# A change to a kernel

A Trainium2 kernel in raw Bass. Each change is traced through the code before it is run; then its result is given, and at the end why.

## The inputs

From the reference program:

~~~python
kernel_name = 'mk_xattn_ffn_d4_seqx_r8_16f22b'
~~~

The reference program's inputs, by name, type and shape:

~~~text
x: float32 [32, 128, 128]
ctx_1024: float32 [32, 128, 128]
mask_BxS2_ff1: float32 [32, 128]
mask_1x1xSxS2_bk0: bool [1, 1, 128, 128]
L0_xattn_Wq: float32 [128, 128]
L0_xattn_bq: float32 [128]
L0_xattn_Wk: float32 [128, 128]
L0_xattn_bk: float32 [128]
L0_xattn_Wv: float32 [128, 128]
L0_xattn_bv: float32 [128]
L0_xattn_Wo: float32 [128, 128]
L0_xattn_bo: float32 [128]
L0_ffn_gate_W: float32 [8, 128]
L0_ffn_expert_W: float32 [8, 128, 128]
L0_ffn_out_W: float32 [128, 128]
L1_xattn_wq: float32 [128, 128]
L1_xattn_wk: float32 [128, 128]
L1_xattn_wv: float32 [128, 128]
L1_xattn_ln_gamma: float32 [128]
L1_xattn_ln_beta: float32 [128]
L1_xattn_dense_w: float32 [128, 128]
L1_xattn_dense_b: float32 [128]
L1_ffn_Wg: float32 [8, 128]
L1_ffn_W1: float32 [8, 128, 512]
L1_ffn_b1: float32 [8, 512]
L1_ffn_W2: float32 [8, 512, 128]
L1_ffn_b2: float32 [8, 128]
L2_xattn_W_q: float32 [128, 128]
L2_xattn_b_q: float32 [128]
L2_xattn_W_k: float32 [128, 128]
L2_xattn_b_k: float32 [128]
L2_xattn_W_v: float32 [128, 128]
L2_xattn_b_v: float32 [128]
L2_xattn_W_o: float32 [128, 128]
L2_xattn_b_o: float32 [128]
L2_ffn_centroid: float32 [8, 128]
L2_ffn_Wg: float32 [8, 128, 342]
L2_ffn_bg: float32 [8, 342]
L2_ffn_W1: float32 [8, 128, 342]
L2_ffn_b1: float32 [8, 342]
L2_ffn_W2: float32 [8, 342, 128]
L2_ffn_b2: float32 [8, 128]
L3_xattn_Wq: float32 [1024, 128]
L3_xattn_bq: float32 [1024]
L3_xattn_Wk: float32 [1024, 128]
L3_xattn_bk: float32 [1024]
L3_xattn_Wv: float32 [1024, 128]
L3_xattn_bv: float32 [1024]
L3_xattn_Wo: float32 [128, 1024]
L3_xattn_bo: float32 [128]
L3_ffn_gate_w: float32 [8, 128]
L3_ffn_We: float32 [8, 128, 128]
~~~

## The kernel

This version passes the check below. Parts that the changes do not touch are left out, as marked.

~~~python
from contextlib import ExitStack
import concourse.bass as bass
from concourse import mybir
F32 = mybir.dt.float32
BF16 = mybir.dt.bfloat16
U8 = mybir.dt.uint8
I32 = mybir.dt.int32
ALU = mybir.AluOpType
ACT = mybir.ActivationFunctionType
AX = mybir.AxisListType
P = 128
B = 32
# ... lines 13 to 19 left out
NEG = -3.38e38
def ds(start, n):
    return bass.ds(start, n)
class Arena:
    def __init__(self, tensor, words):
        self.tensor, self.words, self.at, self.held = tensor, words, 0, words
    def restart(self):
        self.at = 0
# ... lines 28 to 43 left out
    def shaped(self, piece, shape, n, dtype):
# ... lines 45 to 48 left out
        sizes = {f"a{i}": s for i, s in enumerate(shape)}
        return piece if len(shape) == 1 else piece.rearrange(f"p ({names}) -> p {names}", **sizes)
def program(nc, t, out):
    ctx = ExitStack()
    with ctx:
        def sb(name, shape, dtype=F32):
            return ctx.enter_context(nc.sbuf_tensor(name, shape, dtype))
        def sem(name):
            return ctx.enter_context(nc.semaphore(name))
        x = sb("x", [P, B, P])
        mean = sb("mean", [P, B])
        var_eps = sb("var_eps", [P, B])
        rstd = sb("rstd", [P, B])
        ident = sb("ident", [P, P])
# ... lines 63 to 72 stand in the diff
        gates = {l: sb(f"gate{l}", [P, E]) for l in range(4)}
        expert0 = sb("expert0", [P, 2, P])
        outw0 = sb("outw0", [P, P])
        folded = sb("folded", [P, 2, P])[:]
        we3 = sb("we3", [P, E, P])[:]
        iota_i = sb("iota_i", [P, 64], mybir.dt.int32)[:]
        wide = sb("wide", [P, 8704])[:]
        earlier = sb("earlier", [P, E * E])
        choice_w = sb("choice_w", [P, 3, B])
        ARENA = 33 * 1024
        arena = Arena(sb("arena", [P, ARENA]), ARENA)
        pair = ctx.enter_context(nc.psum_tensor("pair", [P, 1024], F32))
        quad = ctx.enter_context(nc.psum_tensor("quad", [P, 2048], F32))
# ... lines 86 to 89 left out
        x_in = [sem(f"x_in{i}") for i in range(4)]
        ww_in = sem("ww_in")
        x_out = sem("x_out")
# ... lines 93 to 99 stand in the diff
        cols_in = sem("cols_in")
        first_ctx = []
        def barrier(eng, phase):
# ... lines 103 to 114 left out
        def mask_banks(pe, banks, masks):
            for r in range(2):
                rows = slice(64 * r, 64 * r + 64)
                for c in range(2):
# ... lines 119 to 124 stand in the diff
                    group(2 * i + u, u, False)
            for u in range(2):
                group(groups - 2 + u, u, u == 1)
        def load_sync(sp):
            def tokens(i):
                part = slice(i * XL * G, (i + 1) * XL * G)
                sp.dma_start(x[:, part, :], t["x"][part].rearrange("b s d -> s b d")).then_inc(x_in[i], 16)
            def attention_weights(l):
                for n in "kqvo":
                    sp.dma_start(aw[l][n][:], t[f"w{n}{l}"]).then_inc(w_in[l], 16)
                for i, n in ((0, "q"), (1, "k"), (3, "v")):
                    sp.dma_start(acol[l][:, i:i + 1], t[f"b{n}{l}"].rearrange("(p a) -> p a", a=1)).then_inc(w_in[l], 16)
                row = t[f"bo{l}"].rearrange("(a n) -> a n", a=1)
                sp.dma_start(arow[l][:], row.broadcast_to([P, P])).then_inc(w_in[l], 16)
            tokens(0)
            attention_weights(0)
            first_ctx[0](sp)
            for i in range(1, 4):
                tokens(i)
# ... lines 144 to 152 stand in the diff
            sp.dma_start(gates[1][:], t["gate1"]).then_inc(fw_in[1], 16)
            sp.dma_start(wide[:, 0:4096], t["w1_1"]).then_inc(fw_in[1], 16)
            sp.dma_start(wide[:, 4096:8192], t["w2_1"]).then_inc(fw_in[1], 16)
# ... lines 156 to 158 left out
        def keep_where(pool, m, base, step, rows):
            pool.affine_select(out=m, in_=m, compare_op=ALU.is_ge, fill=NEG, base=base,
                               pattern=[[step, P]], channel_multiplier=rows)
        def load_pool(pool):
            pool.memset(neg_half[:], -0.5)
# ... lines 164 to 173 stand in the diff
                                   pattern=[[-1, P]], channel_multiplier=1)
# ... lines 175 to 189 stand in the diff
                pool.memset(m, 0.0)
            pool.drain()
            keep_where(pool, causal, 0, -1, 1)
            keep_where(pool, causal_other, 64, -1, 1)
            keep_where(pool, causal_lower, -64, -1, 1)
# ... lines 195 to 198 left out
            pool.tensor_copy(causal_other[64:128, :], causal_lower[64:128, :])
# ... lines 200 to 211 left out
        bn0 = sb("bn0", [P, G, 6])
        agg0 = sb("agg0", [P, G, 2])
# ... lines 214 to 221 left out
        def scale_bias(dve, l):
            dve.wait_ge(w_in[l], 16 * w_loads[l])
            return dve.tensor_scalar(acol[l][:, 2:3], acol[l][:, 0:1], float(DH) ** -0.5, None, ALU.mult)
        def load_dve(dve):
# ... lines 226 to 236 stand in the diff
        REGION = B * P
        FILL, FILLS = 12, (E * REGION + E * P) // (12 * P)
        UNIT = 2 * G
# ... lines 240 to 254 left out
        where_i = arena.hold([2, B]).bitcast(I32)
        number = arena.hold([B]).bitcast(I32)
        def across(row):
            return row.unsqueeze(1).broadcast_to([P, UNIT, E])
        def along(col):
            return col.unsqueeze(2).broadcast_to([P, UNIT, E])
# ... lines 261 to 266 left out
        def distances(dve, g, logits):
            half = d2[:, (g % 2) * G:(g % 2) * G + G, :]
            return dve.scalar_tensor_tensor(out=half, in0=logits.rearrange("p (b e) -> p b e", b=G), scalar=-2.0,
                                            in1=c2.unsqueeze(1).broadcast_to([P, G, E]), op0=ALU.mult, op1=ALU.add)
# ... lines 271 to 280 left out
        def choose_first(dve, k):
            mine = slice(k * UNIT, k * UNIT + UNIT)
# ... lines 283 to 293 left out
        def choose_second(dve, k):
            mine = slice(k * UNIT, k * UNIT + UNIT)
# ... lines 296 to 319 left out
        def find_rows(dve, k):
            mine = slice(k * UNIT, k * UNIT + UNIT)
# ... lines 322 to 335 left out
                                        xr[:, n, :], None).then_inc(routed, 16)
        def small_heads(l, phase):
            s = twin_sems("heads8", (
# ... lines 339 to 345 stand in the diff
            qT = [arena.take([W]) for _ in range(2)]
            kf = [arena.take([G, P]) for _ in range(2)]
            kv = [arena.take([G, 4, P]) for _ in range(2)]
# ... lines 349 to 367 left out
            T, O, M = quad, bank[6], bank[7]
# ... lines 369 to 373 left out
            N = NG * G
            def strip(r):
                return slice(32 * r, 32 * r + 32)
            def halves(m):
                return fours[m % 3], fours[(m + 1) % 3]
            def bank_of(m, r):
                return halves(m)[r // 2][:, 512 * (r % 2):512 * (r % 2) + 512]
            def m_order():
# ... lines 382 to 384 left out
                for n in range(N):
# ... lines 386 to 388 left out
                    if j == 0 and routes(g):
                        yield "rows", g - 2
                    if n + 1 < N:
# ... lines 392 to 401 left out
            m_emptied = {"turn": s["xnT_ready"], "mt": s["mts_ready"], "q": s["q_evac"], "v": s["v_evac"],
                         "k": s["k_evac"], "out": s["x_done"]}
            if l == 2:
                m_emptied["rows"] = s["rt_copied"]
# ... lines 406 to 434 left out
            def tensor(pe):
                def turn_rows(g):
                    pe.wait_ge(s["xr_ready"], g + 1)
                    dst = m_take(pe, ("rows", g))
# ... lines 439 to 467 left out
                def output(g):
                    pe.wait_ge(s["o_free"], G * g + G)
# ... lines 470 to 472 left out
                    mm.then_inc(s["o_ready"], 1)
                def scores(m):
                    g, j = divmod(m, G)
                    if j == 0:
                        pe.wait_ge(s["q_evac"], g + 1)
# ... lines 478 to 491 stand in the diff
                                       start=False, stop=True, skip_group_check=True)
                    mm.then_inc(s["s_ready"], 1)
                def turn_max(m):
                    pe.wait_ge(s["mhl_ready"], m + 1)
                    dst = m_take(pe, ("mt", m))
                    pe.transpose(dst[:, 0:64].bitcast(BF16), mhl[m % 2], identb[:]).then_inc(s["mt_ready"], 1)
                def turned(n):
                    g, j = divmod(n, G)
                    if n == 0:
# ... lines 501 to 509 stand in the diff
                                      qT[g % 2][strip(r), j * P:(j + 1) * P], start=False, stop=False,
                                      skip_group_check=True)
                    pe.wait_ge(s["mts_ready"], n + 1)
                    for a in range(4):
                        for r in range(4):
                            mm = pe.matmul(bank_of(n, r)[:, a * P:(a + 1) * P], chooser[strip(r), a, :],
                                           mts[n % 2][strip(r), :], start=False, stop=True, skip_group_check=True)
                    mm.then_inc(s["st_ready"], 1)
                def attend(m):
# ... lines 519 to 522 left out
                    if m >= 1:
                        pe.wait_ge(s["o_free"], m)
                    for k, lhs in enumerate((lambda h: values[g % 2][:, j, h, :], lambda h: ones_cols[:, h % 4, :])):
                        for a in range(4):
                            for c in range(4):
                                h = 4 * c + a
                                mm = pe.matmul(O[strip(c), k * P:(k + 1) * P], lhs(h), probs[m % 2][:, h, :],
                                               start=(a == 0), stop=(a == 3), skip_group_check=True)
# ... lines 531 to 535 left out
                    mm.then_inc(s["pv_ready"], 1)
                pe.wait_ge(w_in[l], 16 * w_loads[l])
                pe.wait_ge(consts_in, 1)
# ... lines 539 to 545 left out
                project_k(0, T[:, 0:512])
                project_k(1, T[:, 512:1024])
                turn(0)
                project_q(0, T[:, 1024:1536])
                project_v(0, T[:, 1536:2048])
                turn(1)
                pe.wait_ge(s["marks_ready"], 1)
                for m in range(2):
                    scores(m)
                pe.wait_ge(s["cvec_ready"], 1)
                turn_max(0)
                for n in range(N):
                    g, j = divmod(n, G)
                    turned(n)
                    if j == 3 and g + 2 < NG:
# ... lines 561 to 572 stand in the diff
                        output(g - 1)
                    if j == 2 and g + 1 < NG:
                        project_v(g + 1, m_take(pe, ("v", g + 1)))
                    if j == 3 and g + 2 < NG:
                        project_k(g + 2, m_take(pe, ("k", g + 2)))
                attend(N - 1)
                output(NG - 1)
                barrier(pe, phase)
            def scalar(act):
# ... lines 582 to 587 left out
                def evac_turn(g):
# ... lines 589 to 591 left out
                    act.activation(xnT, M[:], ACT.Copy).then_inc(s["xnT_ready"], 1)
# ... lines 593 to 596 left out
                def evac_v(g, src):
# ... lines 598 to 600 left out
                    act.activation(diagonal(values[g % 2]),
                                   src.rearrange("p (c a e) -> p c a e", a=4, e=DH), ACT.Copy).then_inc(s["v_evac"], 1)
                def evac_rows(g):
                    act.wait_ge(s["rt_ready"], g + 1)
                    act.activation(xrT, M[:], ACT.Copy).then_inc(s["rt_copied"], 1)
# ... lines 606 to 613 stand in the diff
                    act.activation(cT2, gates[2][:], ACT.Square).then_inc(s["c_squared"], 1)
                evac_k(0, T[:, 0:512])
                evac_turn(0)
                evac_k(1, T[:, 512:1024])
                evac_q(0, T[:, 1024:1536])
                evac_turn(1)
                evac_v(0, T[:, 1536:2048])
                turned_max(0)
                for n in range(N):
# ... lines 623 to 631 left out
                    if n + 1 < N:
# ... lines 633 to 640 left out
            def vector(dve):
# ... lines 642 to 663 left out
                def normalise(m):
                    g, j = divmod(m, G)
                    dve.wait_ge(s["pv_ready"], m + 1)
# ... lines 667 to 674 left out
                    mm.then_inc(s["o_free"], 1)
# ... lines 676 to 688 left out
                def residual(g):
                    dve.wait_ge(s["o_ready"], g + 1)
                    dve.wait_ge(s["xb_ready"], g + 1)
                    dve.tensor_tensor(x[:, g * G:(g + 1) * G, :], M[:].rearrange("p (a b) -> p a b", a=G), xb[g % 2],
                                      ALU.add).then_inc(s["x_done"], 1)
# ... lines 694 to 696 left out
                def moments(g):
# ... lines 698 to 702 left out
                    dve.tensor_scalar(var_eps[:, g * G:(g + 1) * G], agg[:, :, 1], LN_EPS, None,
                                      ALU.add).then_inc(s["stats_ready"], 1)
                dve.wait_ge(consts_in, 1)
# ... lines 706 to 712 left out
                dve.tensor_copy(chooser, pick.unsqueeze(2).broadcast_to([P, 4, P])).then_inc(s["marks_ready"], 1)
# ... lines 714 to 735 left out
                        maximum(m, p)
                    split_max(m)
                for n in range(N):
# ... lines 739 to 746 stand in the diff
                        residual(g - 1)
                        moments(g - 1)
                    if j == 3 and 1 <= g < NG - 1 and l == 2:
# ... lines 750 to 752 left out
                    if n + 2 < N:
# ... lines 754 to 758 left out
                normalise(N - 1)
# ... lines 760 to 762 left out
            def gpsimd(pool):
# ... lines 764 to 768 left out
                def residual(g):
                    if g >= 2:
                        pool.wait_ge(s["x_done"], g - 1)
                    pool.tensor_tensor(xb[g % 2], x[:, g * G:(g + 1) * G, :],
                                       cvec.unsqueeze(1).broadcast_to([P, G, P]), ALU.add).then_inc(s["xb_ready"], 1)
# ... lines 774 to 782 left out
                                       pattern=[[1, P]], channel_multiplier=-1)
                    pool.drain().then_inc(s["tables_ready"], 1)
                for u in range(2):
                    pool.memset(values[u].rearrange("p a b c -> p (a b c)"), 0.0).then_inc(s["zero_ready"], 1)
                for u in range(2):
                    mm = pool.memset(mhl[u], 0.0)
                mm.then_inc(s["zero_ready"], 1)
                pool.wait_ge(s["marks_ready"], 1)
                pool.wait_ge(s["kv_ready"], 1)
                masked(1)
                pool.wait_ge(s["cvec_ready"], 1)
                residual(0)
                residual(1)
# ... lines 796 to 800 left out
                if l == 0:
                    for g in range(NG):
# ... lines 803 to 806 left out
                        if g >= 2:
                            residual(g)
                            pool.wait_ge(s["stats_ready"], g - 1)
# ... lines 810 to 812 left out
                    for g in (NG - 2, NG - 1):
                        pool.wait_ge(s["stats_ready"], g + 1)
                        rstd_of(pool, g * G)
                else:
                    for n in range(N):
# ... lines 818 to 826 left out
                        if j == 3 and g >= 1:
                            pool.wait_ge(s["stats_ready"], g)
                            rstd_of(pool, (g - 1) * G).then_inc(s["rstd_ready"], 1)
                        if n >= 16:
                            pool.wait_ge(s["rows_ready"], (n - 16) // UNIT + 1)
                            pool.wait_ge(s["pv_ready"], n)
                            scatter(pool, n - 16)
                    pool.wait_ge(s["stats_ready"], NG)
# ... lines 835 to 841 left out
        def rank_below(dve, logits, cmp, cmp2, rank, below, n=G):
            mine = logits.unsqueeze(3).broadcast_to([P, n, E, E])
            other = logits.unsqueeze(2).broadcast_to([P, n, E, E])
            early = earlier[:].unsqueeze(1).broadcast_to([P, n, E * E]).rearrange("p g (e f) -> p g e f", e=E)
            dve.tensor_tensor(cmp, other, mine, ALU.is_gt)
            dve.tensor_tensor(cmp2, other, mine, ALU.is_equal)
# ... lines 848 to 857 left out
        def narrow(l, phase):
            s = twin_sems("narrow", (
                "xn_ready", "tr_ready", "xnT_ready", "logits_ready", "logits_copied", "exp_ready", "weights_ready",
                "y_ready", "low_free", "high_free", "scaled", "summed", "added", "stats_ready", "fold_ready",
                "folded", "out_ready"))
            n_exp = 2 if l == 0 else E
            N = NG * G
            PAIRS = N // 2
# ... lines 866 to 891 left out
            def tensor(pe):
# ... lines 893 to 916 left out
                for n in range(N):
# ... lines 918 to 934 left out
            def scalar(act):
                if l == 0:
                    act.wait_ge(s["fold_ready"], 1)
                    act.activation(folded.rearrange("p e m -> p (e m)"), bank[4][:, 0:2 * P], ACT.Copy).then_inc(s["folded"], 1)
                for g in range(NG):
                    act.wait_ge(s["tr_ready"], g + 1)
                    act.activation(xnT[:, g, :], bank[g % 2], ACT.Copy).then_inc(s["xnT_ready"], 1)
                act.wait_ge(s["logits_copied"], 1)
                act.activation(ez, z, ACT.Exp).then_inc(s["exp_ready"], 1)
                if l == 3:
                    act.wait_ge(s["weights_ready"], 1)
                    for q in range(PAIRS):
                        if q >= 2:
                            act.wait_ge(s["summed"], q - 1)
                        for i in range(2):
                            n = 2 * q + i
                            act.wait_ge(s["y_ready"], n + 1)
                            for e in range(4):
                                mm = act.activation(scaled[q % 2][:, i, e, :], high(n)[:, e * P:(e + 1) * P], ACT.Copy,
# ... lines 954 to 957 left out
            def vector(dve):
# ... lines 959 to 966 left out
                def bc(col):
                    return col.unsqueeze(2).broadcast_to([P, B, E])
                def best_two():
                    wide_order = order.unsqueeze(1).broadcast_to([P, B, E])
# ... lines 971 to 1043 left out
                for q in range(PAIRS):
# ... lines 1045 to 1048 left out
                    elif q % 2:
                        g = q // 2
                        stats_of(dve, g * G, bn, agg).then_inc(s["stats_ready"], 1)
# ... lines 1052 to 1054 left out
            def gpsimd(pool):
                if l == 0:
                    for g in range(NG):
                        pool.wait_ge(s["stats_ready"], g + 1)
# ... lines 1059 to 1070 left out
        def linear_attention(phase):
            RING = 5
            s = twin_sems("pipelines", (
                "ctx_in0", "ctx_in1", "xn_ready", "proj_ready", "proj_free", "var_ready", "rs_ready", "kg_ready",
                "k_final", "v_ready", "qT_ready", "kv_masked", "att_normed", "yvar_ready", "yrs_ready", "yn_ready",
                "yg_ready", "xb_ready", "x_done", "stats_ready", "ring_ready", "masks_ready",
# ... lines 1077 to 1103 left out
            half = arena.take([3 * G])
            ones = arena.take([P])
            swap = arena.take([G, DH, P])
            rows = [arena.take([G, P]) for _ in range(2)]
# ... lines 1108 to 1146 left out
            def sync(sp):
                for i in range(4):
                    sp.dma_start(w[:, i, :], t["w1"][i]).then_inc(ww_in, 16)
                for i in range(3):
                    row = t["row1"][i].rearrange("(a n) -> a n", a=1)
                    sp.dma_start(gb[:, i, :], row.broadcast_to([P, P])).then_inc(ww_in, 16)
# ... lines 1153 to 1280 left out
            def scalar(act):
                def keep_turn(g):
# ... lines 1283 to 1285 left out
                    act.activation(xnT, src, ACT.Copy).then_inc(emptied(("turn", g)), 1)
# ... lines 1287 to 1307 left out
                def keep_rows(g):
# ... lines 1309 to 1313 left out
                    act.activation(ctxT[g % 2], src, ACT.Copy).then_inc(emptied(("rows", g)), 1)
# ... lines 1315 to 1346 left out
            def vector(dve):
# ... lines 1348 to 1411 left out
                def residual(g):
                    dve.wait_ge(s["yg_ready"], g + 1)
                    dve.wait_ge(s["xb_ready"], g + 1)
                    dve.tensor_tensor(x[:, g * G:(g + 1) * G, :], xb[g % 2], y[g % 2], ALU.add).then_inc(s["x_done"], 1)
                    dve.drain()
                    stats_of(dve, g * G, bnx, aggx).then_inc(s["stats_ready"], 1)
# ... lines 1418 to 1457 left out
            def gpsimd(pool):
# ... lines 1459 to 1494 left out
                def shifted(g):
                    if g >= 2:
                        pool.wait_ge(s["x_done"], g - 1)
                    pool.tensor_tensor(xb[g % 2], x[:, g * G:(g + 1) * G, :], bc(gb[:, 1, :]), ALU.add
                                       ).then_inc(s["xb_ready"], 1)
# ... lines 1500 to 1513 left out
                for i in range(-2, NG + 3):
# ... lines 1515 to 1523 left out
                    if 0 <= i - 3 < NG:
                        pool.wait_ge(s["stats_ready"], i - 2)
# ... lines 1526 to 1530 left out
        def expert_choice(phase):
# ... lines 1532 to 1562 left out
            def sync(sp):
                sp.dma_start(b1c, t["b1_1"]).then_inc(fw_in[1], 16)
                for e in range(E):
                    row = t["b2_1"][e].rearrange("(a n) -> a n", a=1)
                    sp.dma_start(b2p[K * (e % 2):K * (e % 2) + K, e // 2, :], row.broadcast_to([K, P])).then_inc(fw_in[1], 16)
                barrier(sp, phase)
            def tensor(pe):
                def prep(g, u, j, first=False):
                    pe.wait_ge(s["oh_ready"], G * g + j + 1)
                    if j == 0:
                        if not first:
                            pe.wait_ge(s["x_done"], g)
# ... lines 1575 to 1658 left out
            def scalar(act):
# ... lines 1660 to 1662 left out
                def prep(g, u, j):
                    act.wait_ge(s["ga_ready"], G * g + j + 1)
                    act.activation(exT[u][:, :, j * K:(j + 1) * K], bank[0][:].rearrange("p (e k) -> p e k", e=E),
                                   ACT.Copy).then_inc(s["ga_evac"], 1)
                    act.wait_ge(s["pt_ready"], G * g + j + 1)
                    act.activation(weightedT[u][:, j, :, :].rearrange("p e k -> p (e k)"), bank[1][:],
                                   ACT.Copy).then_inc(s["pt_evac"], 1)
# ... lines 1670 to 1686 left out
            def vector(dve):
# ... lines 1688 to 1733 left out
                dve.drain().then_inc(s["x_done"], 1)
                def one_hot(g, u, j, first=False):
# ... lines 1736 to 1738 left out
                    dve.tensor_tensor(onehot[j % 2], iota.unsqueeze(1).broadcast_to([P, E, K]),
                                      slot[:, ds(g * G + j, 1), :].rearrange("p a e -> p (a e)").unsqueeze(2)
                                      .broadcast_to([P, E, K]), ALU.is_equal).then_inc(s["oh_ready"], 1)
# ... lines 1742 to 1745 left out
                def group(g, u, last, choosing=False, late=False):
# ... lines 1747 to 1767 left out
                    dve.tensor_tensor(here, here, bank[0][:].rearrange("p (a m) -> p a m", a=G), ALU.add
                                      ).then_inc(s["x_done"], 1)
                    dve.drain()
                    stats_of(dve, g * G, bn, agg).then_inc(s["stats_ready"], 1)
# ... lines 1772 to 1775 left out
            def gpsimd(pool):
# ... lines 1777 to 1783 left out
                def weigh(g, j, first=False):
# ... lines 1785 to 1787 left out
                    pool.tensor_tensor(weighted[j % 2], onehot[j % 2],
                                       gate_of[:, ds(g * G + j, 1), :].rearrange("p a e -> p (a e)").unsqueeze(2)
                                       .broadcast_to([P, E, K]), ALU.mult).then_inc(s["pg_ready"], 1)
# ... lines 1791 to 1793 left out
                def group(g, u, last):
# ... lines 1795 to 1797 left out
                    pool.wait_ge(s["stats_ready"], g + 1)
# ... lines 1799 to 1802 left out
        def gated_experts(phase):
# ... lines 1804 to 1819 left out
            half = arena.take([2 * B])
# ... lines 1821 to 1912 left out
            def scalar(act):
                for g in range(2):
                    act.wait_ge(s["tr_ready"], g + 1)
                    act.activation(xrT[g], bank[g], ACT.Copy).then_inc(s["xrT_ready"], 1)
# ... lines 1917 to 1919 left out
                act.activation(bcols[0:FR].rearrange("p i n -> p (i n)"), cols_bank, ACT.Copy
                               ).then_inc(s["bcols_copied"], 1)
                def copy_weights(n):
# ... lines 1923 to 1925 left out
                    act.activation(wt[n % 2], wide[:, ds(e * STEP, 2 * F)], ACT.Copy).then_inc(s["w_ready"], 1)
# ... lines 1927 to 1940 left out
            def vector(dve):
# ... lines 1942 to 1959 left out
                dve.tensor_tensor(fill, total.unsqueeze(2).broadcast_to([P, E, B]),
                                  stepsf[:, TILES:TILES + B].unsqueeze(1).broadcast_to([P, E, B]), ALU.is_gt)
# ... lines 1962 to 1975 left out
                dve.tensor_tensor(tcmp, stepsf[:, 0:TILES].unsqueeze(2).broadcast_to([P, TILES, E]),
                                  ends.unsqueeze(1).broadcast_to([P, TILES, E]), ALU.is_ge)
# ... lines 1978 to 1980 left out
                dve.tensor_tensor(tcmp, tcmp, skip.unsqueeze(1).broadcast_to([P, TILES, E]), ALU.mult)
# ... lines 1982 to 1993 left out
                def places(n):
                    part = slice(n, n + SLOTS)
# ... lines 1996 to 2045 left out
            def gpsimd(pool):
                pool.memset(half, 0.5)
# ... lines 2048 to 2059 left out
                def root(i):
                    part = slice(i * B // 4, (i + 1) * B // 4)
                    flat = dist.rearrange("p a b -> p (a b)")
                    pool.tensor_tensor(flat[:, part], flat[:, part], half[:, part], ALU.pow).then_inc(s["root_ready"], 1)
# ... lines 2064 to 2076 left out
        def wide_heads(phase):
            RING = 4
            s = twin_sems("pipelines", (
                "ctx_in0", "ctx_in1", "cols_ready", "xn_ready", "s_ready", "max_ready", "exp_done", "inv_ready",
                "norm_ready", "cvec_ready", "xb_ready", "x_done", "stats_ready",
# ... lines 2082 to 2108 left out
            S = [pair[:, 0:1024], quad[:, 0:1024]]
# ... lines 2110 to 2138 left out
            place = {key: divmod(i, RING)[::-1] for i, key in enumerate(ring_order())}
# ... lines 2140 to 2155 left out
            def load_results(sp, g):
                if g >= 2:
                    sp.wait_ge(gated["stats_ready"], g - 1)
                for i in range(2):
                    rows = slice((i * B + g * G) * P, (i * B + g * G + G) * P)
                    sp.dma_start(yg[g % 2][:, i, :, :], done[rows].rearrange("(r p) d -> p r d", p=P)
                                 ).then_inc(gated[f"y_in{g}"], 16)
            def add_results(dve, g):
# ... lines 2164 to 2171 left out
                stats_of(dve, g * G, bn2, agg2).then_inc(gated["stats_ready"], 1)
            def rstd_results(pool, g):
                pool.wait_ge(gated["stats_ready"], g + 1)
                rstd_of(pool, g * G).then_inc(gated["rstd_ready"], 1)
            def sync(sp):
                load_results(sp, 0)
                load_results(sp, 1)
                for i, name in enumerate("qkvo"):
                    sp.dma_start(wide[:, i * 1024:(i + 1) * 1024], t[f"w{name}3"]).then_inc(w_in[3], 16)
                sp.dma_start(bcol[:, 0:3, :], t["bqkv3"]).then_inc(w_in[3], 16)
                sp.dma_start(bo, t["bo3"].rearrange("(a n) -> a n", a=1).broadcast_to([P, P])).then_inc(w_in[3], 16)
# ... lines 2183 to 2188 left out
            def tensor(pe):
# ... lines 2190 to 2210 left out
                def scores(t):
                    g, j, o = t // 8, t // 2 % G, t % 2
                    if t % 8 == 0:
                        ring_copied(pe, ("q", g, HB - 1))
# ... lines 2215 to 2221 stand in the diff
                            mm = pe.matmul(S[o][:, r * 512 + i * P:r * 512 + (i + 1) * P],
                                           qT[g % 2][rows, 4 * o + i, j * P:(j + 1) * P],
                                           kT[g % 2][rows, 4 * o + i, j * P:(j + 1) * P],
                                           start=False, stop=(i == 3), skip_group_check=True)
                    mm.then_inc(s["s_ready"], 1)
# ... lines 2227 to 2233 left out
                def attend(t):
# ... lines 2235 to 2240 left out
                    for i in range(4):
                        for r in range(2):
                            h = 8 * o + 2 * i + r
                            mm = pe.matmul(dst[64 * r:64 * r + 64, i * P:(i + 1) * P],
                                           values[g % 2][:, j, h * 64:(h + 1) * 64], probsT[t % 2][:, 4 * r + i, :],
                                           start=True, stop=True, skip_group_check=True)
# ... lines 2247 to 2255 left out
                pe.wait_ge(w_in[3], 16 * LOADS)
# ... lines 2257 to 2264 left out
                scores(0)
                scores(1)
# ... lines 2267 to 2269 left out
                for t8 in range(N8):
                    if t8 + 2 < N8:
                        scores(t8 + 2)
# ... lines 2273 to 2287 left out
            def scalar(act):
                def turned(g):
                    src = ring_read(act, ("turn", g))
                    act.activation(xnT, src, ACT.Copy).then_inc(emptied(("turn", g)), 1)
                def keep(n, g, c):
# ... lines 2293 to 2296 left out
                    elif n == "v":
                        j, a = divmod(c, 2)
                        act.activation(values[g % 2][:, j, a * 512:(a + 1) * 512], src, ACT.Copy
                                       ).then_inc(emptied((n, g, c)), 1)
                def exps(t, half):
                    if half == 0:
                        act.wait_ge(s["max_ready"], t + 1)
                    for i in range(4 * half, 4 * half + 4):
                        mm = act.activation(probs[t % 3][:, i, :], S[t % 2][:, i * P:(i + 1) * P], ACT.Exp,
                                            bias=minus_max[t % 3][:, i:i + 1], accum_out=total[t % 3][:, i:i + 1])
                    if half == 1:
                        mm.then_inc(s["exp_done"], 1)
                def copy_o(t):
                    src = ring_read(act, ("o", t))
                    act.activation(attnT[t // 2 % 2][:, 4 * (t % 2):4 * (t % 2) + 4, :].rearrange("p a q -> p (a q)"),
                                   src, ACT.Copy).then_inc(emptied(("o", t)), 1)
# ... lines 2313 to 2339 left out
            def vector(dve):
# ... lines 2341 to 2356 left out
                def maximum(t):
                    dve.wait_ge(s["s_ready"], t + 1)
                    dve.tensor_reduce(minus_max[t % 3], S[t % 2].rearrange("p (a k) -> p a k", a=8), AX.X, ALU.max,
# ... lines 2360 to 2367 left out
                def residual(n):
                    src = ring_read(dve, ("y", n))
                    if n % G == 0:
                        dve.wait_ge(s["xb_ready"], n // G + 1)
                    mm = dve.tensor_tensor(x[:, n, :], src[:, 0:P], xb[n // G % 2][:, n % G, :], ALU.add)
                    mm.then_inc(emptied(("y", n)), 1)
                def spread(g):
# ... lines 2375 to 2377 left out
                    mm.then_inc(s["x_done"], 1)
                def moments(g):
# ... lines 2380 to 2384 left out
                    dve.tensor_scalar(var_eps[:, g * G:(g + 1) * G], agg[:, :, 1], LN_EPS, None,
                                      ALU.add).then_inc(s["stats_ready"], 1)
                add_results(dve, 0)
                normed(0)
                dve.wait_ge(w_in[3], 16 * LOADS)
                dve.tensor_scalar(bcol[:, 3, :], bcol[:, 0, :], SCALE, None, ALU.mult)
                dve.tensor_copy(vrep, bcol[:, 2, :].unsqueeze(2).broadcast_to([P, HB, P]))
# ... lines 2392 to 2431 left out
            def gpsimd(pool):
                def normalise(t):
                    pool.wait_ge(s["inv_ready"], t + 1)
                    for r in range(2):
                        part = probs[t % 3][:, 4 * r:4 * r + 4, :]
                        pool.tensor_tensor(part, part, inv[t % 3][:, 4 * r:4 * r + 4].unsqueeze(2).broadcast_to([P, 4, P]),
                                           ALU.mult).then_inc(s["norm_ready"], 1)
                def residual(g):
                    if g >= 2:
                        pool.wait_ge(s["x_done"], g - 1)
                    pool.tensor_tensor(xb[g % 2], x[:, g * G:(g + 1) * G, :],
                                       cvec.unsqueeze(1).broadcast_to([P, G, P]), ALU.add).then_inc(s["xb_ready"], 1)
# ... lines 2444 to 2448 left out
                for t8 in range(N8):
# ... lines 2450 to 2455 left out
                    if t8 % 8 == 7 and t8 >= 8:
                        pool.wait_ge(s["stats_ready"], t8 // 8)
                        rstd_of(pool, (t8 // 8 - 1) * G)
                pool.wait_ge(s["stats_ready"], NG)
# ... lines 2460 to 2476 left out
        for n, make in enumerate(makers):
# ... lines 2478 to 2500 left out
def kernel(**inputs):
# ... lines 2502 to 2506 left out
    lay = {"x": a("x"), "ctxT": np.ascontiguousarray(a("ctx_1024").reshape(B * P, P).T)}
    for l, names in ((0, "L0_xattn_{}{}"), (2, "L2_xattn_{}_{}")):
        for n in "qkvo":
            w, b = a(names.format("W", n)), a(names.format("b", n))
            lay[f"w{n}{l}"], lay[f"b{n}{l}"] = np.ascontiguousarray(w.T), b
    lay["gate0"] = np.ascontiguousarray(a("L0_ffn_gate_W").T)
    lay["expert0"] = np.ascontiguousarray(a("L0_ffn_expert_W")[:2].swapaxes(0, 1))
    lay["outw0"] = np.ascontiguousarray(a("L0_ffn_out_W").T)
    lay["gate2"] = np.ascontiguousarray(a("L2_ffn_centroid").T)
# ... lines 2516 to 2520 left out
    for n in "qkv":
        lay[f"w{n}3"] = a(f"L3_xattn_W{n}").T
    lay["wo3"] = a("L3_xattn_Wo").T.reshape(8, P, P).swapaxes(0, 1).reshape(P, -1)
    lay["bqkv3"] = np.stack([a(f"L3_xattn_b{n}") for n in "qkv"]).reshape(3, 8, P).transpose(2, 0, 1)
    lay["bo3"] = a("L3_xattn_bo")
    lay["gate1"] = np.ascontiguousarray(a("L1_ffn_Wg").T)
# ... lines 2527 to 2532 left out
    lay["mask1"] = np.ascontiguousarray(a("mask_BxS2_ff1").T)
    lay["gate3"] = np.ascontiguousarray(a("L3_ffn_gate_w").T)
# ... lines 2535 to 2547 left out
~~~

## The check

Each version is built for the chip and then run in the instruction-level simulator with its race detector on. The run must end, and the outputs must be finite and agree with the reference within bounds. A version can fail by a data race, a semaphore race, a deadlock, NaN or inf, wrong values, a read of memory that it has not written, or a refusal by the build. The simulator fills memory that was never written with NaN and refuses most reads of bytes that still belong to an earlier tile.

## Change 1, to the kernel above

~~~diff
--- before.py
+++ after.py
@@ -63,10 +63,11 @@
         identb = sb("identb", [P, P], BF16)
         ones_cols = sb("ones_cols", [P, 4, 32])
         neg_half = sb("neg_half", [P, G])
-        mask_bias = {l: {n: [sb(f"mask{n}{l}{half}", [P, P], BF16)[:] for half in ("own", "other")] for n in names}
-                     for l, names in ((0, "S"), (2, "ST"), (3, "S"))}
-        mask_bias[0]["T"] = mask_bias[0]["S"]
-        mask_words = sb("mask_words", [P, 2, 2, P // 4], I32)
+        causal_bias = [sb(f"causal_{half}", [P, P], BF16)[:] for half in ("own", "other")]
+        mask_turns = {l: {n: [sb(f"mask{n}{l}by{32 * k}", [P, P], BF16)[:] for k in range(4)] for n in names}
+                      for l, names in ((0, "S"), (2, "ST"))}
+        mask_turns[0]["T"] = mask_turns[0]["S"]
+        mask_words = sb("mask_words", [P, 2, 4, P // 4], I32)
         aw = {l: {n: sb(f"w{n}{l}", [P, P]) for n in "qkvo"} for l in (0, 2)}
         acol = {l: sb(f"acol{l}", [P, 4]) for l in (0, 2)}
         arow = {l: sb(f"arow{l}", [P, P]) for l in (0, 2)}
@@ -93,7 +94,7 @@
         fw_in = {l: sem(f"fw_in{l}") for l in range(4)}
         fw_loads = {0: 4, 1: 3 + 1 + E + 1, 2: 2 + 1 + 1, 3: 2}
         w_in = {l: sem(f"w_in{l}") for l in range(4)}
-        w_loads = {0: 8, 2: 8 + 6}
+        w_loads = {0: 8, 2: 8 + 14}
         setup_v = sem("setup_v")
         setup_r = sem("setup_r")
         consts_in = sem("consts_in")
@@ -119,6 +120,13 @@
                     pe.matmul(banks[r][64 * c:64 * c + 64, :], identb[rows, rows],
                               masks[r ^ c][rows, :].unsqueeze(1).broadcast_to([64, 4, P]), start=True, stop=False,
                               skip_group_check=True)
+        def mask_four(pe, banks, turns):
+            for c in range(4):
+                for r in range(4):
+                    rows = slice(32 * r, 32 * r + 32)
+                    pe.matmul(banks[r][32 * c:32 * c + 32, :], identb[rows, rows],
+                              turns[(c - r) % 4][rows, :].unsqueeze(1).broadcast_to([32, 4, P]), start=True,
+                              stop=False, skip_group_check=True)
         def loop(eng, group, groups=NG, done=0):
             with eng.Fori(done // 2, groups // 2 - 1) as i:
                 for u in range(2):
@@ -144,9 +152,10 @@
             attention_weights(2)
             for i in range(2):
                 sp.dma_start(mask_words[:, i, 0, :], t["mask2"][i]).then_inc(w_in[2], 16)
-                for h in range(2):
-                    sp.dma_start(mask_words[64 * h:64 * h + 64, i, 1, :],
-                                 t["mask2"][i, 64 - 64 * h:128 - 64 * h]).then_inc(w_in[2], 16)
+                for k in range(1, 4):
+                    cut = P - 32 * k
+                    sp.dma_start(mask_words[0:cut, i, k, :], t["mask2"][i, P - cut:P]).then_inc(w_in[2], 16)
+                    sp.dma_start(mask_words[cut:P, i, k, :], t["mask2"][i, 0:P - cut]).then_inc(w_in[2], 16)
             sp.dma_start(gates[0][:], t["gate0"]).then_inc(fw_in[0], 16)
             sp.dma_start(expert0[:], t["expert0"]).then_inc(fw_in[0], 16)
             sp.dma_start(outw0[:], t["outw0"]).then_inc(fw_in[0], 16)
@@ -164,10 +173,8 @@
             pool.memset(ident[:], 0.0)
             pool.memset(identb[:], 0.0)
             pool.memset(ones_cols[:], 0.0)
-            band, band_other = mask_bias[0]["S"]
-            band_lower = arena.tensor[:, ARENA - 64:ARENA].bitcast(BF16)
-            for m in (band, band_other, band_lower):
-                pool.memset(m, 0.0)
+            band = mask_turns[0]["S"][0]
+            pool.memset(band, 0.0)
             pool.drain()
             for m in (ident, identb):
                 pool.affine_select(out=m[:], in_=m[:], compare_op=ALU.not_equal, fill=1.0, base=0,
@@ -175,15 +182,18 @@
             for j in range(4):
                 pool.memset(ones_cols[:, j, 8 * j:8 * j + 8], 1.0)
             keep_where(pool, band, 64, -1, 1)
-            keep_where(pool, band_other, 0, 1, -1)
-            keep_where(pool, band_lower, 0, -1, 1)
             pool.drain()
             keep_where(pool, band, 64, 1, -1)
-            pool.drain()
-            pool.tensor_copy(band_other[64:128, :], band_lower[64:128, :])
             pool.drain().then_inc(consts_in, 1)
+        def band_turns(act):
+            turns = mask_turns[0]["S"]
+            for k in range(1, 4):
+                for r in range(4):
+                    f = (r + k) % 4
+                    mm = act.activation(turns[k][32 * r:32 * r + 32, :], turns[0][32 * f:32 * f + 32, :], ACT.Copy)
+            return mm
         def later_consts(pool):
-            causal, causal_other = mask_bias[3]["S"]
+            causal, causal_other = causal_bias
             causal_lower = arena.tensor[:, ARENA - 64:ARENA].bitcast(BF16)
             pool.memset(earlier[:], 1.0)
             for m in (causal, causal_other, causal_lower):
@@ -226,11 +236,8 @@
             first_stats(dve, 0)
             first_stats(dve, 1)
             scale_bias(dve, 0).then_inc(cols_in, 1)
-        def later_masks(dve):
-            scale_bias(dve, 2)
-            for i, n in enumerate("ST"):
-                for h, m in enumerate(mask_bias[2][n]):
-                    dve.tensor_scalar(m, mask_words[:, i, h, :].bitcast(U8), -1.0, -NEG, ALU.add, ALU.mult)
+        def later_mask(dve, i, k):
+            dve.tensor_scalar(mask_turns[2]["ST"[i]][k], mask_words[:, i, k, :].bitcast(U8), -1.0, -NEG, ALU.add, ALU.mult)
         TILES = 2 * B + E
         ROW = P + 2
         FAR = 1e6
@@ -339,7 +346,8 @@
                 "ctx_in0", "ctx_in1", "vcol_ready", "cvec_mm", "cvec_ready", "marks_ready", "zero_ready",
                 "xn_ready", "tr_ready", "xnT_ready", "q_ready", "q_evac", "k_ready", "k_evac", "kv_ready",
                 "v_mm", "v_evac", "s_ready", "s_free", "mhl_ready", "mt_ready", "mts_ready", "st_ready", "st_free",
-                "pv_ready", "o_free", "o_ready", "x_done", "xb_ready", "stats_ready") + ((
+                "pv_ready", "o_free", "o_ready", "x_done", "xb_ready", "stats_ready",
+                "band_turned") + ((
                 "tables_ready", "c_squared", "rstd_ready", "xr_ready", "rt_ready", "rt_copied", "sel_ready",
                 "rows_ready") if l == 2 else ()))
             arena.restart()
@@ -478,14 +486,15 @@
                         pe.wait_ge(s["kv_ready"], g + 1)
                     if m >= 1:
                         pe.wait_ge(s["s_free"], 2 * m)
-                    mask_banks(pe, [bank_of(m, 0), bank_of(m, 1)], mask_bias[l]["S"])
                     if m == 0:
                         pe.wait_ge(s["k_evac"], 2)
+                        if l == 0:
+                            pe.wait_ge(s["band_turned"], 1)
                     elif m == 1:
                         pe.wait_ge(s["v_evac"], 1)
                     else:
                         pe.wait_ge(s["st_free"], 2 * (m - 2) + 1)
-                    mask_banks(pe, [bank_of(m, 2), bank_of(m, 3)], mask_bias[l]["S"])
+                    mask_four(pe, [bank_of(m, r) for r in range(4)], mask_turns[l]["S"])
                     for r in range(4):
                         mm = pe.matmul(bank_of(m, r), qT[g % 2][strip(r), j * P:(j + 1) * P],
                                        kv[g % 2][strip(r), j, :, :].rearrange("p a k -> p (a k)"),
@@ -501,9 +510,8 @@
                         pe.wait_ge(s["s_free"], 1)
                     else:
                         pe.wait_ge(s["st_free"], 2 * n)
-                    mask_banks(pe, [bank_of(n, 0), bank_of(n, 1)], mask_bias[l]["T"])
                     pe.wait_ge(s["s_free"], min(2 * n + 3, 2 * N))
-                    mask_banks(pe, [bank_of(n, 2), bank_of(n, 3)], mask_bias[l]["T"])
+                    mask_four(pe, [bank_of(n, r) for r in range(4)], mask_turns[l]["T"])
                     for a in range(4):
                         for r in range(4):
                             pe.matmul(bank_of(n, r)[:, a * P:(a + 1) * P], kv[g % 2][strip(r), j, a, :],
@@ -561,12 +569,12 @@
                         turn(g + 2)
                     if j == 0 and routes(g):
                         turn_rows(g - 2)
-                    if n + 2 < N:
-                        scores(n + 2)
                     if n >= 1:
                         attend(n - 1)
                     if n + 1 < N:
                         turn_max(n + 1)
+                    if n + 2 < N:
+                        scores(n + 2)
                     if j == 0 and g + 1 < NG:
                         project_q(g + 1, m_take(pe, ("q", g + 1)))
                     if j == 1 and g >= 1:
@@ -606,8 +614,10 @@
                 def turned_max(m):
                     act.wait_ge(s["mt_ready"], m + 1)
                     act.activation(mts[m % 2], M[:, 0:64].bitcast(BF16), ACT.Copy).then_inc(s["mts_ready"], 1)
+                act.wait_ge(consts_in, 1)
+                if l == 0:
+                    band_turns(act).then_inc(s["band_turned"], 1)
                 act.wait_ge(w_in[l], 16 * w_loads[l])
-                act.wait_ge(consts_in, 1)
                 act.wait_ge(cols_in, 1)
                 act.activation(vcol, ident[:], ACT.Identity, bias=acol[l][:, 3:4], scale=0.0).then_inc(s["vcol_ready"], 1)
                 if l == 2:
@@ -739,8 +749,10 @@
                     g, j = divmod(n, G)
                     if l == 0 and j == 0 and g + 2 < NG:
                         first_stats(dve, g + 2)
-                    if l == 0 and n == 7:
-                        later_masks(dve)
+                    if l == 0 and n == 6:
+                        scale_bias(dve, 2)
+                    if l == 0 and 7 <= n < 15:
+                        later_mask(dve, (n - 7) // 4, (n - 7) % 4)
                     if j == 1 and g + 2 < NG:
                         normed(g + 2)
                     if j == 2 and g >= 1:
@@ -2215,7 +2227,7 @@
                         ring_copied(pe, ("k", g, HB - 1))
                     if t >= 2:
                         pe.wait_ge(s["exp_done"], t - 1)
-                    mask_banks(pe, [S[o][:, r * 512:(r + 1) * 512] for r in range(2)], mask_bias[3]["S"])
+                    mask_banks(pe, [S[o][:, r * 512:(r + 1) * 512] for r in range(2)], causal_bias)
                     for i in range(4):
                         for r in range(2):
                             rows = slice(64 * r, 64 * r + 64)
~~~

### Trace

1. Hunks in order.
- Masks: `mask_bias` becomes `causal_bias` (2 tiles) and `mask_turns` (4 bf16 tiles per name); `mask_words` grows to `[P, 2, 4, P // 4]`.
- `w_loads[2]`: 8+6 becomes 8+14.
- New `mask_four`: 32×32 matmuls into four banks.
- `load_sync`: six rotated mask DMAs per `i` instead of two.
- `load_pool`: only `band` is built; `band_turns` on ScalarE makes turns 1 to 3; `later_consts` uses `causal_bias`.
- `later_masks` becomes `later_mask(i, k)`.
- New semaphore `band_turned`.
- `scores` and `turned`: one `mask_four` after both waits.
- PE loop: `scores(n + 2)` moves after `attend` and `turn_max`.
- ScalarE prologue: `consts_in` wait first, then `band_turns`.
- VectorE: `scale_bias` at n=6, one `later_mask` per n from 7 to 14.
- `wide_heads`: renamed mask argument.

2. Does the load count match? `attention_weights(2)` issues 4+3+1 = 8. Masks: per `i`, one plus 3×2 = 7; two make 14. Total 22, so `16 * w_loads[2]` = 352 is reached exactly when all have landed. No shortfall, no early pass.

3. Rotation content for layer 2. k=1: `cut` = 96; partitions 0:96 take mask rows 32:128, partitions 96:128 take rows 0:32. k=3: `cut` = 32; 0:32 take 96:128, 32:128 take 0:96. So turn k at partition p holds mask row (p+32k)%128, with every byte of `mask_words` written. `band_turns` gives strip r of turn k strip (r+k)%4 of turn 0, the same rule. `mask_four` sends `turns[(c - r) % 4][rows]`, strip r, to output strip c: its content is mask strip (r+c-r)%4 = c. Check r=3, c=0: turn 1, strip 3 is strip 0. Correct.

4. Is the band itself still right? `keep_where(band, 64, -1, 1)` keeps j ≤ p+64, then a drain, then `keep_where(band, 64, 1, -1)` keeps j ≥ p-64. The removed `band_other` and `band_lower` only built the half rotation. The last drain increments `consts_in` after both selects, and the memset is drained before them.

5. ScalarE reads turn 0 after `act.wait_ge(consts_in, 1)`; the twelve copies all read turn 0 and write only turns 1 to 3, so no copy reads another's output. The increment rides on the last activation; the Trainium skill describes ScalarE's queue as strict FIFO, and earlier copies precede it on that queue. `Copy` of -3.38e38 is finite in bf16. Input and output start at different multiples of 32; the skill does not forbid this for one-input ScalarE operands. PE waits `band_turned` at m=0 before its first `mask_four`; later uses, including `turned` through the alias `["T"]`, follow on PE. Nothing rewrites the turns.

6. Could `band_turned` wedge or leak between layers? It is waited and incremented only for l=0, both sides guarded alike. Before the increment ScalarE waits on `consts_in` alone, which Pool raises unconditionally. `twin_sems` is left out; how it allots the extra semaphore is not visible.

7. PSUM rules in `mask_four`. Each matmul has K=32, M=32, N=512 fp32: one bank, one quadrant c. `start=True` clears bits for that bank × quadrant only, and the four c values cover the bank. The following `start=False` scores then accumulate on all 128 partitions. Row tile r writes only `bank_of(·, r)`, and score, `kv` and chooser matmuls for bank r also use `strip(r)`. Thus two row tiles do not meet in one bank within a group. Operand shapes agree: lhsT `[32,32]` bf16, moving `[32,4,128]` bf16, output `[32,512]`.

8. Bank reuse across groups. Call the bank pairs F0 to F2; group m uses F[m%3] and F[(m+1)%3]. `scores(m)` waits `s_free` 2m, covering its first pair last used by scores m-1's second half, then for m≥2 `st_free` 2(m-2)+1, covering the first half of `turned(m-2)`. `mask_four` now follows both. For m=2: `s_free` 4 and `st_free` 1. For m=31: 62 and 59. `turned(n)` waits `st_free` 2n (n≥1) and `s_free` min(2n+3, 64): n=0 gives 1 then 3; n=31 gives 62 and 64. Masks moved only later, behind waits already there. At m=0 the wait `k_evac` 2, and at m=1 `v_evac` 1, still precede the writes.

9. Does moving `scores(n + 2)` form a cycle? At n, `turn_max(n+1)` needs `mhl_ready` n+2, that is scores n+1, issued in PE trip n-1 or, for n=0, in the prologue. VectorE makes maxima 0 and 1 in its prologue and, by `if n + 2 < N`, m=n+2 in trip n. So trip n-1 makes m=n+1 without needing scores n+2. `attend(n-1)` needs probabilities of n-1 and `o_free` n-1, that is `normalise(n-2)`; both trace to earlier scores. n=0: no attend, `turn_max(1)` uses scores 1. n=16: `turn_max(17)` uses scores 17 from trip 15. n=30: `attend(29)`, `turn_max(31)`, no scores. `scores` never calls `m_take`, so the order on M is unchanged. ScalarE's loop body and VectorE's inner order are left out; no printed line makes either need scores n+2 first.

10. Inputs of moved scores: for m=4, at n=2, `q_evac` 2 comes from `project_q(1)` at n=0, and `kv_ready` 2 from `masked(1)` in Pool's prologue. Available before.

11. VectorE masks: n=7..10 give i=0, k=0..3; n=11..14 give i=1, k=0..3. All eight tiles are written. The `w_in[2]` wait is in `scale_bias` at n=6, ahead on the same engine. The consumer is layer 2's PE, in a later phase; VectorE's phase-end lines are left out, but printed engines end in `barrier`. At n=6 the wait depends on SP DMAs only, as far as printed.

12. Space: masks grow from 2048 to 3584 bytes, `mask_words` from 512 to 1024, a growth of 2048 bytes per partition. The printed top-level tensors total about 205.6 thousand bytes of about 208 KiB; any allocations in omitted lines cannot be added. No overflow follows from the printed lines.

13. Weighing: the riskiest new access is PE's first read of the ScalarE-made turns, closed by `pe.wait_ge(s["band_turned"], 1)`; the next is the moved scores, whose predecessors belong to earlier trips or, like `turned(n)`, come before them in the same trip. Unseen semaphore and space totals leave a small build risk. The forecast is that the version will pass.

Verdict before the run: it passes the check (chance of passing: 86 in 100).

### Result

The version passed the check. It also gave the right result on a Trainium2 chip.

## Why change 1 passed

A near version failed with a data race:

~~~text
RaceCondition: Serialization hazard (Pool instruction with Q7 core 2 reading SBUF partitions 32-47 then Pool instruction with Q7 core 0 reading SBUF partitions 32-47): the earlier instruction is Pool instruction #20 and engine Pool is only synchronized with Pool instructions through #18 when the current instruction issues; two Q7 cores both reading, or both writing, the same 16 SBUF partitions at the same time can corrupt data and hang the Pool engine (seen on trn2 hardware). Make the Pool engine wait for the earlier instruction's completion before it issues the current one.
Earlier instruction:
[cut]
~~~

From that version to this one:

~~~diff
--- before.py
+++ after.py
@@ -186,10 +186,10 @@
             keep_where(pool, band, 64, 1, -1)
             pool.drain().then_inc(consts_in, 1)
-        def band_turns(pool):
+        def band_turns(act):
             turns = mask_turns[0]["S"]
             for k in range(1, 4):
                 for r in range(4):
                     f = (r + k) % 4
-                    mm = pool.tensor_copy(turns[k][32 * r:32 * r + 32, :], turns[0][32 * f:32 * f + 32, :])
+                    mm = act.activation(turns[k][32 * r:32 * r + 32, :], turns[0][32 * f:32 * f + 32, :], ACT.Copy)
             return mm
         def later_consts(pool):
@@ -615,6 +615,8 @@
                     act.wait_ge(s["mt_ready"], m + 1)
                     act.activation(mts[m % 2], M[:, 0:64].bitcast(BF16), ACT.Copy).then_inc(s["mts_ready"], 1)
+                act.wait_ge(consts_in, 1)
+                if l == 0:
+                    band_turns(act).then_inc(s["band_turned"], 1)
                 act.wait_ge(w_in[l], 16 * w_loads[l])
-                act.wait_ge(consts_in, 1)
                 act.wait_ge(cols_in, 1)
                 act.activation(vcol, ident[:], ACT.Identity, bias=acol[l][:, 3:4], scale=0.0).then_inc(s["vcol_ready"], 1)
@@ -798,6 +800,4 @@
                     mm = pool.memset(mhl[u], 0.0)
                 mm.then_inc(s["zero_ready"], 1)
-                if l == 0:
-                    band_turns(pool).then_inc(s["band_turned"], 1)
                 pool.wait_ge(s["marks_ready"], 1)
                 pool.wait_ge(s["kv_ready"], 1)
~~~

The easiest place to break was the making of turns 1 to 3, where each strip read from `turns[0]` starts at a different partition from the strip written. On Pool that start matters. In the near version, `turns[0][32 * f:32 * f + 32, :]` with f = 1 puts core 0 on partitions 32-47. The earlier instruction had core 2 there, which fits an operand starting at partition 0. The message cuts off the earlier instruction and names neither line. The later one is likely the first copy, k = 1, r = 0. Pool was synchronised only through #18, so #20 could still be running. The rule, that two cores must not both read or both write the same 16 partitions at once, comes from the message. The GPSIMD page adds that consecutive Pool instructions are no barrier between cores.

The passing version runs the copies as `act.activation(..., ACT.Copy)`, so no Q7 core takes part. `act.wait_ge(consts_in, 1)` now precedes them, and that count comes from `pool.drain().then_inc(consts_in, 1)` after the last `keep_where`. The last copy raises `band_turned`, and PE waits for it before its first `mask_four`. The kernel before change 1 also had a Pool copy whose operands both start at partition 64, into `band_other[64:128, :]`; a `pool.drain()` stood directly before it.

The trace in hindsight. Step 5 decided it: the `consts_in` wait, the increment on the last copy and PE's wait close the new producer. The counts recompute: 22 loads and 352, twelve copies, 2048 bytes of growth, 205616 bytes for the printed tensors taking E as 8 and G as 4.

Steps 6, 9, 10, 11 and 12 leaned on left-out lines: `twin_sems`, the ScalarE and VectorE loop bodies, `masked`, the phase end and the space total. The pass settles those doubts for the check, and the correct chip result shows no harm in that run. The trace did not weigh why ScalarE rather than Pool makes the strips; the near version supplies that.

To carry over. When a change copies strips between different start partitions, check which engine does it: on Pool, the core serving a partition shifts with the operand's start, so an earlier Pool instruction with another start that also reads, or also writes, the same partitions needs a completed wait or drain in between.
